# Pool-engine initialisation of the scan's staging buffers before the state-space layers

A Trainium2 kernel in raw Bass, reviewed for correctness before it was run.

## The reference

~~~python
import numpy as np
import jax
import jax.numpy as jnp
def _softmax(x, axis=-1):
    return jax.nn.softmax(x, axis=axis)
def _gelu(x):
    return jax.nn.gelu(x, approximate=True)
def _silu(x):
    return jax.nn.silu(x)
def _sigmoid(x):
    return jax.nn.sigmoid(x)
def _layernorm(x, axis=-1, eps=1e-05):
    m = jnp.mean(x, axis=axis, keepdims=True)
    v = jnp.var(x, axis=axis, keepdims=True)
    return (x - m) / jnp.sqrt(v + eps)
def _scatter_add(tgt, idx, src, axis=0):
    return tgt.at[idx].add(src)
def _segment_sum(src, seg, n):
    return jax.ops.segment_sum(src, seg, n)
kernel_name = 'mk_cond_resid_d4_seqx_r4_2d7332'
def setup_inputs(seed: int=0):
    np.random.seed(seed)
    _w = jnp.asarray
    def _rec_inputs():
        import jax
        import jax.numpy as jnp
        _rk = jax.random.key(seed)
        x = 7.22e-05 + 1 * jax.random.normal(jax.random.fold_in(_rk, 1), (64, 64, 256), jnp.float32)
        _lenS = 64 - jax.random.randint(jax.random.fold_in(_rk, 7), (64,), 0, max(1, 64 // 4) + 1, jnp.int32)
        _lenS2 = 64 - jax.random.randint(jax.random.fold_in(_rk, 8), (64,), 0, max(1, 64 // 4) + 1, jnp.int32)
        cond_2048 = 0.997298 + 0.498944 * jax.random.normal(jax.random.fold_in(_rk, 11), (64, 512), jnp.float32)
        return (x, cond_2048)
    x, cond_2048 = _rec_inputs()
    def _L0_cond_setup():
        import jax, jax.numpy as jnp
        import numpy as np
        EPS_IN = 1e-05
        EPS_DM = 1e-08
        def _dcoef(weight, style):
            return jax.lax.rsqrt(jnp.einsum('oi,bi->bo', jnp.square(weight), jnp.square(style)) + EPS_DM)
        key = jax.random.key(seed)
        ks = jax.random.split(key, 7)
        B, S, H = (8, 256, 256)
        lim = 1.0 / np.sqrt(H)
        u = lambda k, shp: jax.random.uniform(k, shp, jnp.float32, -lim, lim)
        return {'x': jax.random.normal(ks[0], (B, S, H), jnp.float32), 'q_weight': u(ks[1], (H, H)), 'k_weight': u(ks[2], (H, H)), 'v_weight': u(ks[3], (H, H)), 'w_weight': u(ks[4], (H, H)), 'u_weight': u(ks[5], (H, H)), 'styles': jax.random.normal(ks[6], (B, 2 * H), jnp.float32) * 0.5 + 1.0, 'num_heads': 16}
    _L0_cond_all = _L0_cond_setup()
    _L0_cond_in = {k: v for k, v in _L0_cond_all.items() if k in ('q_weight', 'k_weight', 'v_weight', 'w_weight', 'u_weight')}
    del _L0_cond_all
    def _L1_cond_setup():
        import jax, jax.numpy as jnp
        import numpy as np
        EPS_IN = 1e-05
        EPS_DM = 1e-08
        def _dcoef(weight, style):
            return jax.lax.rsqrt(jnp.einsum('oi,bi->bo', jnp.square(weight), jnp.square(style)) + EPS_DM)
        key = jax.random.key(seed)
        ks = jax.random.split(key, 7)
        B, S, H = (8, 256, 256)
        lim = 1.0 / np.sqrt(H)
        u = lambda k, shp: jax.random.uniform(k, shp, jnp.float32, -lim, lim)
        return {'x': jax.random.normal(ks[0], (B, S, H), jnp.float32), 'q_weight': u(ks[1], (H, H)), 'k_weight': u(ks[2], (H, H)), 'v_weight': u(ks[3], (H, H)), 'w_weight': u(ks[4], (H, H)), 'u_weight': u(ks[5], (H, H)), 'styles': jax.random.normal(ks[6], (B, 2 * H), jnp.float32) * 0.5 + 1.0, 'num_heads': 16}
    _L1_cond_all = _L1_cond_setup()
    _L1_cond_in = {k: v for k, v in _L1_cond_all.items() if k in ('q_weight', 'k_weight', 'v_weight', 'w_weight', 'u_weight')}
    del _L1_cond_all
    def _L2_cond_setup():
        import jax, jax.numpy as jnp
        import numpy as np
        B, S, D_MODEL, D_INNER, D_STATE = (4, 1024, 256, 512, 16)
        key = jax.random.key(seed)
        ks = jax.random.split(key, 12)
        inp = {'x': jax.random.normal(ks[0], (B, S, D_MODEL), jnp.float32), 't_emb': jax.random.normal(ks[1], (B, D_INNER), jnp.float32), 'W_in': jax.random.normal(ks[2], (2 * D_INNER, D_MODEL), jnp.float32) * 0.02, 'W_conv': jax.random.normal(ks[3], (D_INNER, 1, 4), jnp.float32) * 0.1, 'b_conv': jnp.zeros((D_INNER,), jnp.float32), 'ln_g': jnp.ones((D_INNER,), jnp.float32), 'ln_b': jnp.zeros((D_INNER,), jnp.float32), 'W_xproj': jax.random.normal(ks[4], (3 * D_STATE, D_INNER), jnp.float32) * 0.02, 'W_dt': jax.random.normal(ks[5], (D_STATE, D_STATE), jnp.float32) * 0.01, 'b_dt': jax.random.uniform(ks[6], (D_STATE,), jnp.float32) * 0.1, 'A_log': jax.random.normal(ks[7], (D_STATE,), jnp.float32) * 0.1, 'D': jnp.ones((D_INNER,), jnp.float32) * 0.1, 'W_out': jax.random.normal(ks[8], (D_MODEL, D_INNER), jnp.float32) * 0.02}
        return inp
    _L2_cond_all = _L2_cond_setup()
    _L2_cond_in = {k: v for k, v in _L2_cond_all.items() if k in ('W_in', 'W_conv', 'b_conv', 'ln_g', 'ln_b', 'W_xproj', 'W_dt', 'b_dt', 'A_log', 'D', 'W_out')}
    del _L2_cond_all
    def _L3_cond_setup():
        import jax, jax.numpy as jnp
        import numpy as np
        B, S, D_MODEL, D_INNER, D_STATE = (4, 1024, 256, 512, 16)
        key = jax.random.key(seed)
        ks = jax.random.split(key, 12)
        inp = {'x': jax.random.normal(ks[0], (B, S, D_MODEL), jnp.float32), 't_emb': jax.random.normal(ks[1], (B, D_INNER), jnp.float32), 'W_in': jax.random.normal(ks[2], (2 * D_INNER, D_MODEL), jnp.float32) * 0.02, 'W_conv': jax.random.normal(ks[3], (D_INNER, 1, 4), jnp.float32) * 0.1, 'b_conv': jnp.zeros((D_INNER,), jnp.float32), 'ln_g': jnp.ones((D_INNER,), jnp.float32), 'ln_b': jnp.zeros((D_INNER,), jnp.float32), 'W_xproj': jax.random.normal(ks[4], (3 * D_STATE, D_INNER), jnp.float32) * 0.02, 'W_dt': jax.random.normal(ks[5], (D_STATE, D_STATE), jnp.float32) * 0.01, 'b_dt': jax.random.uniform(ks[6], (D_STATE,), jnp.float32) * 0.1, 'A_log': jax.random.normal(ks[7], (D_STATE,), jnp.float32) * 0.1, 'D': jnp.ones((D_INNER,), jnp.float32) * 0.1, 'W_out': jax.random.normal(ks[8], (D_MODEL, D_INNER), jnp.float32) * 0.02}
        return inp
    _L3_cond_all = _L3_cond_setup()
    _L3_cond_in = {k: v for k, v in _L3_cond_all.items() if k in ('W_in', 'W_conv', 'b_conv', 'ln_g', 'ln_b', 'W_xproj', 'W_dt', 'b_dt', 'A_log', 'D', 'W_out')}
    del _L3_cond_all
    return {'x': x, 'cond_2048': cond_2048, 'L0_cond_q_weight': _L0_cond_in['q_weight'], 'L0_cond_k_weight': _L0_cond_in['k_weight'], 'L0_cond_v_weight': _L0_cond_in['v_weight'], 'L0_cond_w_weight': _L0_cond_in['w_weight'], 'L0_cond_u_weight': _L0_cond_in['u_weight'], 'L1_cond_q_weight': _L1_cond_in['q_weight'], 'L1_cond_k_weight': _L1_cond_in['k_weight'], 'L1_cond_v_weight': _L1_cond_in['v_weight'], 'L1_cond_w_weight': _L1_cond_in['w_weight'], 'L1_cond_u_weight': _L1_cond_in['u_weight'], 'L2_cond_W_in': _L2_cond_in['W_in'], 'L2_cond_W_conv': _L2_cond_in['W_conv'], 'L2_cond_b_conv': _L2_cond_in['b_conv'], 'L2_cond_ln_g': _L2_cond_in['ln_g'], 'L2_cond_ln_b': _L2_cond_in['ln_b'], 'L2_cond_W_xproj': _L2_cond_in['W_xproj'], 'L2_cond_W_dt': _L2_cond_in['W_dt'], 'L2_cond_b_dt': _L2_cond_in['b_dt'], 'L2_cond_A_log': _L2_cond_in['A_log'], 'L2_cond_D': _L2_cond_in['D'], 'L2_cond_W_out': _L2_cond_in['W_out'], 'L3_cond_W_in': _L3_cond_in['W_in'], 'L3_cond_W_conv': _L3_cond_in['W_conv'], 'L3_cond_b_conv': _L3_cond_in['b_conv'], 'L3_cond_ln_g': _L3_cond_in['ln_g'], 'L3_cond_ln_b': _L3_cond_in['ln_b'], 'L3_cond_W_xproj': _L3_cond_in['W_xproj'], 'L3_cond_W_dt': _L3_cond_in['W_dt'], 'L3_cond_b_dt': _L3_cond_in['b_dt'], 'L3_cond_A_log': _L3_cond_in['A_log'], 'L3_cond_D': _L3_cond_in['D'], 'L3_cond_W_out': _L3_cond_in['W_out']}
def reference(x, cond_2048, L0_cond_q_weight, L0_cond_k_weight, L0_cond_v_weight, L0_cond_w_weight, L0_cond_u_weight, L1_cond_q_weight, L1_cond_k_weight, L1_cond_v_weight, L1_cond_w_weight, L1_cond_u_weight, L2_cond_W_in, L2_cond_W_conv, L2_cond_b_conv, L2_cond_ln_g, L2_cond_ln_b, L2_cond_W_xproj, L2_cond_W_dt, L2_cond_b_dt, L2_cond_A_log, L2_cond_D, L2_cond_W_out, L3_cond_W_in, L3_cond_W_conv, L3_cond_b_conv, L3_cond_ln_g, L3_cond_ln_b, L3_cond_W_xproj, L3_cond_W_dt, L3_cond_b_dt, L3_cond_A_log, L3_cond_D, L3_cond_W_out):
    import jax
    import jax.numpy as jnp
    def _L0_cond_ref(x, q_weight, k_weight, v_weight, w_weight, u_weight, styles, num_heads):
        import jax, jax.numpy as jnp
        import numpy as np
        EPS_IN = 1e-05
        EPS_DM = 1e-08
        def _dcoef(weight, style):
            return jax.lax.rsqrt(jnp.einsum('oi,bi->bo', jnp.square(weight), jnp.square(style)) + EPS_DM)
        B, S, H = x.shape
        nh = num_heads
        d = H // nh
        scale = jnp.asarray(d, x.dtype) ** (-0.5)
        s1 = styles[:, :H]
        s2 = styles[:, H:]
        x = x * s1[:, None, :]
        mu = jnp.mean(x, axis=-1, keepdims=True)
        var = jnp.mean(jnp.square(x - mu), axis=-1, keepdims=True)
        x = (x - mu) * jax.lax.rsqrt(var + EPS_IN)
        q_dc = _dcoef(q_weight, s1)
        k_dc = _dcoef(k_weight, s1)
        v_dc = _dcoef(v_weight, s1)
        w_dc = _dcoef(w_weight, s2)
        u_dc = _dcoef(u_weight, s2)
        def heads(t):
            return t.reshape(B, S, nh, d).transpose(0, 2, 1, 3)
        q = heads(jnp.einsum('bsh,oh->bso', x, q_weight) * q_dc[:, None, :])
        k = heads(jnp.einsum('bsh,oh->bso', x, k_weight) * k_dc[:, None, :])
        v_flat = jnp.einsum('bsh,oh->bso', x, v_weight) * v_dc[:, None, :] * s2[:, None, :]
        skip = v_flat
        v = heads(v_flat)
        attn = jnp.einsum('bhqd,bhkd->bhqk', q, k) * scale
        attn = jax.nn.softmax(attn, axis=-1)
        out = jnp.einsum('bhqk,bhkd->bhqd', attn, v).transpose(0, 2, 1, 3).reshape(B, S, H)
        out = jnp.einsum('bsh,oh->bso', out, w_weight) * w_dc[:, None, :]
        skip = jnp.einsum('bsh,oh->bso', skip, u_weight) * u_dc[:, None, :]
        return out + skip
    def _L1_cond_ref(x, q_weight, k_weight, v_weight, w_weight, u_weight, styles, num_heads):
        import jax, jax.numpy as jnp
        import numpy as np
        EPS_IN = 1e-05
        EPS_DM = 1e-08
        def _dcoef(weight, style):
            return jax.lax.rsqrt(jnp.einsum('oi,bi->bo', jnp.square(weight), jnp.square(style)) + EPS_DM)
        B, S, H = x.shape
        nh = num_heads
        d = H // nh
        scale = jnp.asarray(d, x.dtype) ** (-0.5)
        s1 = styles[:, :H]
        s2 = styles[:, H:]
        x = x * s1[:, None, :]
        mu = jnp.mean(x, axis=-1, keepdims=True)
        var = jnp.mean(jnp.square(x - mu), axis=-1, keepdims=True)
        x = (x - mu) * jax.lax.rsqrt(var + EPS_IN)
        q_dc = _dcoef(q_weight, s1)
        k_dc = _dcoef(k_weight, s1)
        v_dc = _dcoef(v_weight, s1)
        w_dc = _dcoef(w_weight, s2)
        u_dc = _dcoef(u_weight, s2)
        def heads(t):
            return t.reshape(B, S, nh, d).transpose(0, 2, 1, 3)
        q = heads(jnp.einsum('bsh,oh->bso', x, q_weight) * q_dc[:, None, :])
        k = heads(jnp.einsum('bsh,oh->bso', x, k_weight) * k_dc[:, None, :])
        v_flat = jnp.einsum('bsh,oh->bso', x, v_weight) * v_dc[:, None, :] * s2[:, None, :]
        skip = v_flat
        v = heads(v_flat)
        attn = jnp.einsum('bhqd,bhkd->bhqk', q, k) * scale
        attn = jax.nn.softmax(attn, axis=-1)
        out = jnp.einsum('bhqk,bhkd->bhqd', attn, v).transpose(0, 2, 1, 3).reshape(B, S, H)
        out = jnp.einsum('bsh,oh->bso', out, w_weight) * w_dc[:, None, :]
        skip = jnp.einsum('bsh,oh->bso', skip, u_weight) * u_dc[:, None, :]
        return out + skip
    def _L2_cond_ref(x, t_emb, W_in, W_conv, b_conv, ln_g, ln_b, W_xproj, W_dt, b_dt, A_log, D, W_out):
        import jax, jax.numpy as jnp
        import numpy as np
        B, S, D_MODEL, D_INNER, D_STATE = (4, 1024, 256, 512, 16)
        d_inner = W_conv.shape[0]
        d_state = A_log.shape[0]
        xr, gate = jnp.split(x @ W_in.T, 2, axis=-1)
        xr = xr + t_emb[:, None, :]
        xc = jax.lax.conv_general_dilated(xr.transpose(0, 2, 1), W_conv, (1,), [(3, 0)], feature_group_count=d_inner, dimension_numbers=('NCH', 'OIH', 'NCH')) + b_conv[None, :, None]
        xc = jax.nn.silu(xc).transpose(0, 2, 1)
        mu = xc.mean(-1, keepdims=True)
        var = xc.var(-1, keepdims=True)
        xn = (xc - mu) / jnp.sqrt(var + 1e-05) * ln_g + ln_b
        Bm, Cm, dt = jnp.split(xn @ W_xproj.T, 3, axis=-1)
        dt = jnp.tanh(dt @ W_dt.T + b_dt) * 0.01
        A = -jnp.tanh(A_log)
        Ad = 1.0 + dt * A
        Bd = Bm * jnp.minimum(jnp.linalg.norm(xn, axis=-1, keepdims=True), 1.0)
        h0 = jnp.zeros((xn.shape[0], d_state, d_inner), xn.dtype)
        def step(h, inputs):
            ad, bd, xt, ct = inputs
            h = jnp.clip(h * ad[:, :, None] + bd[:, :, None] * xt[:, None, :], -10.0, 10.0)
            yt = jnp.einsum('bd,bdh->bh', ct, h)
            return (h, yt)
        _, ys = jax.lax.scan(step, h0, (Ad.transpose(1, 0, 2), Bd.transpose(1, 0, 2), xn.transpose(1, 0, 2), Cm.transpose(1, 0, 2)))
        y = ys.transpose(1, 0, 2) + D * xn
        return y * jax.nn.silu(gate) @ W_out.T
    def _L3_cond_ref(x, t_emb, W_in, W_conv, b_conv, ln_g, ln_b, W_xproj, W_dt, b_dt, A_log, D, W_out):
        import jax, jax.numpy as jnp
        import numpy as np
        B, S, D_MODEL, D_INNER, D_STATE = (4, 1024, 256, 512, 16)
        d_inner = W_conv.shape[0]
        d_state = A_log.shape[0]
        xr, gate = jnp.split(x @ W_in.T, 2, axis=-1)
        xr = xr + t_emb[:, None, :]
        xc = jax.lax.conv_general_dilated(xr.transpose(0, 2, 1), W_conv, (1,), [(3, 0)], feature_group_count=d_inner, dimension_numbers=('NCH', 'OIH', 'NCH')) + b_conv[None, :, None]
        xc = jax.nn.silu(xc).transpose(0, 2, 1)
        mu = xc.mean(-1, keepdims=True)
        var = xc.var(-1, keepdims=True)
        xn = (xc - mu) / jnp.sqrt(var + 1e-05) * ln_g + ln_b
        Bm, Cm, dt = jnp.split(xn @ W_xproj.T, 3, axis=-1)
        dt = jnp.tanh(dt @ W_dt.T + b_dt) * 0.01
        A = -jnp.tanh(A_log)
        Ad = 1.0 + dt * A
        Bd = Bm * jnp.minimum(jnp.linalg.norm(xn, axis=-1, keepdims=True), 1.0)
        h0 = jnp.zeros((xn.shape[0], d_state, d_inner), xn.dtype)
        def step(h, inputs):
            ad, bd, xt, ct = inputs
            h = jnp.clip(h * ad[:, :, None] + bd[:, :, None] * xt[:, None, :], -10.0, 10.0)
            yt = jnp.einsum('bd,bdh->bh', ct, h)
            return (h, yt)
        _, ys = jax.lax.scan(step, h0, (Ad.transpose(1, 0, 2), Bd.transpose(1, 0, 2), xn.transpose(1, 0, 2), Cm.transpose(1, 0, 2)))
        y = ys.transpose(1, 0, 2) + D * xn
        return y * jax.nn.silu(gate) @ W_out.T
    x = x + _L0_cond_ref(x, L0_cond_q_weight, L0_cond_k_weight, L0_cond_v_weight, L0_cond_w_weight, L0_cond_u_weight, cond_2048, 16)
    x = x + _L1_cond_ref(x, L1_cond_q_weight, L1_cond_k_weight, L1_cond_v_weight, L1_cond_w_weight, L1_cond_u_weight, cond_2048, 16)
    x = x + _L2_cond_ref(x, cond_2048, L2_cond_W_in, L2_cond_W_conv, L2_cond_b_conv, L2_cond_ln_g, L2_cond_ln_b, L2_cond_W_xproj, L2_cond_W_dt, L2_cond_b_dt, L2_cond_A_log, L2_cond_D, L2_cond_W_out)
    x = x + _L3_cond_ref(x, cond_2048, L3_cond_W_in, L3_cond_W_conv, L3_cond_b_conv, L3_cond_ln_g, L3_cond_ln_b, L3_cond_W_xproj, L3_cond_W_dt, L3_cond_b_dt, L3_cond_A_log, L3_cond_D, L3_cond_W_out)
    return x
_drawn_inputs = setup_inputs
def setup_inputs(seed=0):
    import zlib
    import numpy as np
    out = dict(_drawn_inputs(seed))
    spreads = {'L2_cond_b_conv': (0.0, 0.1),
     'L2_cond_ln_g': (1.0, 0.2),
     'L2_cond_ln_b': (0.0, 0.1),
     'L2_cond_D': (0.10000000149011612, 0.6),
     'L3_cond_b_conv': (0.0, 0.1),
     'L3_cond_ln_g': (1.0, 0.2),
     'L3_cond_ln_b': (0.0, 0.1),
     'L3_cond_D': (0.10000000149011612, 0.6)}
    factors = {'L2_cond_W_dt': 64.0,
     'L2_cond_b_dt': 64.0,
     'L2_cond_A_log': 34.325,
     'L3_cond_W_dt': 64.0,
     'L3_cond_b_dt': 61.369,
     'L3_cond_A_log': 28.627}
    for name, (base, spread) in spreads.items():
        noise = np.random.default_rng([zlib.crc32(name.encode()), seed]).standard_normal(out[name].shape)
        drawn = base * np.exp(spread * noise) if base else spread * noise
        out[name] = jnp.asarray(drawn.astype(out[name].dtype))
    for name, factor in factors.items():
        out[name] = (out[name] * factor).astype(out[name].dtype)
    return out
~~~

## The kernel before

This version failed with a data race:

~~~text
RaceCondition: Serialization hazard (Pool instruction with Q7 core 6 writing SBUF partitions 96-111 then Pool instruction with Q7 core 0 writing SBUF partitions 96-111): the earlier instruction is Pool instruction #93 and engine Pool is only synchronized with Pool instructions through #90 when the current instruction issues; two Q7 cores both reading, or both writing, the same 16 SBUF partitions at the same time can corrupt data and hang the Pool engine (seen on trn2 hardware). Make the Pool engine wait for the earlier instruction's completion before it issues the current one.
Earlier instruction:
I-1122 :  PL Memset out=[dt.float32@Ub0_set:[[2176, 128], [1, 2176]]] mode=Const constant=0  update:S[scan_set]++1
Current instruction:
I-1123 :  PL Memset out=[dt.bfloat16@Uw_set+393216:[[4096, 1], [1, 4096]]] mode=Const constant=16672  update:S[scan_set]++1
~~~

Parts that the change does not touch are left out, as marked.

~~~python
import math
import numpy as np
import concourse.bass as bass
from concourse import mybir
from contextlib import ExitStack
B, S, H, DI, N = 64, 64, 256, 512, 16
HEADS = 16
HD = H // HEADS
P = 128
GB = P // N
G = B // GB
TOK = GB * S
HC, DC = H // P, DI // P
TT = TOK // P
LAYERS = 2
QW = 4
PASSES = G // QW
CH = 4
CHUNKS = S // CH
PARTS = 3
SPREAD = 4
XROWS = SPREAD * PARTS * GB
CROW = XROWS
KROWS = CROW + 1
LANE = 32
XB, XT = 4, 2
HALVES = S // XT
ONE_PAIR = 1.0 + 0x3F80 / 2 ** 23
STRIP = (2 * CH - 1) * GB
MID = (CH - 1) * GB
NB = N + 1
CLIP = 10.0
EPS_IN, EPS_DM = 1e-5, 1e-8
TABLES = PARTS * PARTS + 2 * QW
SSM_LOADS = 6
LN_EXP_SET = 6
LEAST = 1e-18
def cond_resid_kernel(nc, xT, condT, attw, win, wconv, chan, wxp, wdt, dtv, wout, dskip,
                      ident_d, spread_d, fold_d, masks_d, rowmask_d, out):
    f32, bf16 = mybir.dt.float32, mybir.dt.bfloat16
    ALU, ACT, AX = mybir.AluOpType, mybir.ActivationFunctionType, mybir.AxisListType
    ds = bass.ds
    def scratch(name, shape, dt):
        return nc.dram_tensor(name, shape, dt, kind="Internal").ap()
# ... lines 45 to 52 left out
    with es:
        es.enter_context(nc.allow_non_contiguous_dma(reason="a few short columns for each group"))
        def sem(name):
            return es.enter_context(nc.semaphore(name))
        def sb(name, shape, dt=f32, where=None):
            return (where or es).enter_context(nc.sbuf_tensor(name, shape, dt))
        PS = es.enter_context(nc.psum_tensor("PS", [P, 8, 512], f32))
        X = sb("X", [P, G, HC, TOK])
# ... lines 61 to 75 left out
        W = sb("W", [P, 5, HC, H], where=att)
# ... lines 77 to 117 left out
        Dsk = sb("Dsk", [P, DC, 1], where=ssm)
        Uw = sb("Uw", [P, 2, QW, CH, GB, N], bf16, where=ssm)
        By = sb("By", [P, 2, CH, QW, STRIP], bf16, where=ssm)
        Wy = sb("Wy", [P, 2, QW, CH * CH * GB], where=ssm)
# ... lines 122 to 160 left out
        R = sb("R", [P, QW, DI], where=scan)
# ... lines 162 to 205 left out
        passed = sem("wait_passed")
        set_r = sem("scan_set")
        pad_r = sem("pads_set")
        one_r = sem("ones_rows_set")
# ... lines 210 to 212 left out
            ("inputs_staged", "decay_staged", "outputs_staged", "w_ready", "q_ready2", "R_ready", "q_used", "y_ready", "end_q")]
        y_out = [sem("y_out0"), sem("y_out1")]
        tab_zero = sem("table_zeroed")
        po_in = [sem("post_in0"), sem("post_in1")]
        po_mm, yf_r, yg_r, o_mm, po_done = [sem(n) for n in
            ("yturn_mm", "y_sum", "y_gated", "out_mm", "post_done")]
        fin = sem("final")
        turn_bank = (4, 6, 4, 6, 4, 0, 4, 0)
        USED, READY, KEPT, W0 = 16, 20, 2, 32
        Y_STORES = PASSES * (CHUNKS // 2) * 16
        TV_STORES = 2 * PARTS
        PICK = 4 * 16
        XQ = PARTS * 16
        block = es.enter_context(nc.Block())
        def alone(eng):
            eng.sem_inc(passed, 1)
        def words(t):
            return t.reshape([P, math.prod(t.shape[1:])]).bitcast(f32)[:, :]
        def early_half(m, r):
            return m[:, r, :, :].rearrange("p j (e k) -> p j e k", k=S)[:, :, 0:4, :]
        def late_half(m, r):
            return m[:, r, :, :].rearrange("p j (e k) -> p j e k", k=S)[:, :, 4:8, :]
        def diag_of(m, h):
            v = m[:, h, :, :].rearrange("p g (u r) -> p g u r", r=GB)
            return v[:, :, 0:CH * CH:CH + 1, :]
        @block.sync
        def _(sp):
            sp.dma_start(cond[:, :, :], condT).then_inc(cond_in, 16)
            sp.dma_start(Wl[:, 0:5, :, :], attw[0]).then_inc(w_in[0], 16)
            sp.dma_start(masks[:, :], masks_d).then_inc(ld, 16)
            sp.dma_start(ident[:, :], ident_d).then_inc(ld, 16)
            sp.dma_start(Wl[:, 5:10, :, :], attw[1]).then_inc(w_in[1], 16)
            sp.dma_start(X[:, 0, :, :], xT[:, 0]).then_inc(x_in[0], 16)
            sp.dma_start(X[:, 1:G, :, :], xT[:, 1:G]).then_inc(x_in[1], 16)
            sp.dma_start(spread[:, :, :], spread_d).then_inc(ld, 16)
            sp.dma_start(fold[:, :], fold_d).then_inc(ld, 16)
            sp.dma_start(rowmask[:, :], rowmask_d).then_inc(ld, 16)
            sp.wait_ge(w_use, LAYERS)
            def load_front(n):
                for dst, src in ((Win, win), (Wc, wconv), (Ch, chan), (Wx, wxp)):
                    sp.dma_start(dst[:, :, :], src[ds(n, 1)].rearrange("a p c o -> p (a c) o")).then_inc(sw_in, 16)
                for dst, src in ((Wdt, wdt), (dtp, dtv)):
                    sp.dma_start(dst[:, :], src[ds(n, 1)].rearrange("a p o -> (a p) o")).then_inc(sw_in, 16)
            load_front(0)
            sp.wait_ge(x_done, LAYERS * G + 1)
            sp.wait_ge(set_r, 4)
            with sp.Fori(0, LAYERS) as l:
                sp.wait_ge(po_done, l * G + 1)
                for dst, src in ((Wo, wout), (Dsk, dskip)):
                    sp.dma_start(dst[:, :, :], src[ds(l, 1)].rearrange("a p c o -> p (a c) o")).then_inc(so_in, 16)
                def store_gate(n, g):
                    sp.wait_ge(sg_r, n * DC + DC)
                    sp.dma_start(sg_d[ds(g, 1)].rearrange("a p c t -> p (a c) t"), sg[:, :, :]).then_inc(sg_st, 16)
                def store_x(it, g):
                    sp.wait_ge(xf_r, it * DC + DC)
                    sp.dma_start(xn_d[ds(g, 1)].rearrange("a p c t -> p (a c) t"), z[:, :, :]).then_inc(xf_st, 16)
                def store_scan(it, g):
                    sp.wait_ge(C_r, it + 1)
                    sp.wait_ge(am_r, it + 1)
                    alone(sp)
                    def halves(dst, src, done):
                        for b in range(2):
                            sp.dma_start(dst.rearrange("a (j b) n t -> (a j) b n t", b=2)[:, b], src[:, b * S:(b + 1) * S]).then_inc(done, 16)
                    halves(cc_d[ds(g, 1)], Cn, pick_st)
                    halves(a_d[ds(g, 1)], am, pick_st)
                    sp.wait_ge(tv_s, it * 4 + 4)
                    alone(sp)
                    for i in range(PARTS):
                        halves(bpart_d[ds(g, 1), i], tvp[:, i, :], tv_st)
                    sp.wait_ge(xh_r, it * TT + TT)
                    sp.wait_ge(xmi_r, it * TT + TT)
                    sp.wait_ge(xlo_r, it * TT + TT)
                    alone(sp)
                    for j, src in enumerate((xh, xmi, xlo)):
                        sp.dma_start(xpart_d[ds(g, 1), j].rearrange("a (k b) (t c) -> (a b t) k c", k=TT, c=DI),
                                     src[:, :, :]).then_inc(xq_st, 16)
                def stored(groups):
                    n = l * G + groups + 1
                    for landed, dmas in ((pick_st, 4), (tv_st, TV_STORES), (xq_st, 3)):
                        sp.wait_ge(landed, n * (16 * dmas))
                        alone(sp)
                def load_tables(ps):
                    Ub, Cc, At = pass_tables[ps]
                    q0 = ps * QW
                    for i in range(PARTS):
                        for j in range(PARTS):
                            r0 = SPREAD * j * GB + i
                            sp.dma_start(Ub[r0:r0 + SPREAD * (GB - 1) + 1:SPREAD, :, :, :].rearrange("b g n t -> b g (n t)"),
                                         bpart_d[q0:q0 + QW, i, :, 0:NB, :].rearrange("g b n t -> b g (n t)")).then_inc(tab_in[ps], 16)
                    for dst, src in ((Cc, cc_d), (At, a_d)):
                        for g in range(QW):
                            sp.dma_start(dst[:, g, :], src[q0 + g, :, 0:N, :]).then_inc(tab_in[ps], 16)
                def load_x(ps, k):
                    for i in range(PARTS):
                        sp.dma_start(xq[i:XROWS:SPREAD, k % XB, :, :, :].rearrange("p g t c -> p g (t c)"),
                                     xpart_d[ps * QW:ps * QW + QW, :, :, k * (XT * DI):(k + 1) * (XT * DI)]
                                     .rearrange("g j b f -> (j b) g f")).then_inc(xq_in[k % XB], 16)
                def store_y(ps, ck):
                    sp.wait_ge(dv_y, (l * PASSES + ps) * CHUNKS + ck + 1 + KEPT)
                    sp.dma_start(y_d[ck, ps * QW:ps * QW + QW].rearrange("g r c -> (g r) c"), ys[:, ck % 2, :]).then_inc(y_out[ck % 2], 16)
                def load_y(g, u):
                    for b2 in range(2):
                        sp.dma_start(yt[b2 * S:(b2 + 1) * S, u, :, :],
                                     y_d[:, ds(g, 1)].rearrange("k a (t j b) c -> b k t (a j) c", t=CH, b=2)[b2]).then_inc(po_in[u], 16)
                def load_gate(g, u):
                    sp.dma_start(xnp[:, u, :, :], xn_d[ds(g, 1)].rearrange("a p c t -> p (a c) t")).then_inc(po_in[u], 16)
                    sp.dma_start(sgp[:, u, :, :], sg_d[ds(g, 1)].rearrange("a p c t -> p (a c) t")).then_inc(po_in[u], 16)
                store_gate(l * G, 0)
                with sp.Fori(0, QW) as g:
                    store_x(l * G + g, g)
                    store_gate(l * G + g + 1, g + 1)
                    store_scan(l * G + g, g)
                stored(QW)
                load_tables(0)
                with sp.Fori(QW, G - 1) as g:
                    store_x(l * G + g, g)
                    store_gate(l * G + g + 1, g + 1)
                    store_scan(l * G + g, g)
                store_x(l * G + G - 1, G - 1)
                sp.wait_ge(one_r, l + 1)
                for k in range(XB):
                    load_x(0, k)
                store_scan(l * G + G - 1, G - 1)
                stored(G)
                sp.wait_ge(tab_zero, l + 2)
                load_tables(1)
                for ps in range(PASSES):
                    pi = l * PASSES + ps
                    def y_done(n):
                        sp.wait_ge(pe_yq, pi * (2 * S) + 2 * n + USED)
                    for c2 in range(CHUNKS // 2):
                        for s8 in range(4):
                            n = 8 * c2 + 2 * s8 + 1
                            if c2 + 1 < CHUNKS // 2 or ps + 1 < PASSES or s8 < 2:
                                y_done(n)
                            if c2 + 1 < CHUNKS // 2:
                                load_x(ps, 4 * c2 + s8 + XB)
                            elif ps + 1 < PASSES:
                                load_x(ps + 1, s8)
                            elif s8 == 0:
                                alone(sp)
                                for h in range(2):
                                    sp.wait_ge(y_out[h], l * Y_STORES + Y_STORES // PASSES + 16)
                                    alone(sp)
                                load_y(0, 0)
                            elif s8 == 1:
                                load_y(1, 1)
                            if s8 == 0 and (c2 or ps):
                                store_y(ps - (c2 == 0), (2 * c2 - 1) % CHUNKS)
                            if s8 == 2:
                                store_y(ps, 2 * c2)
                        if ps + 1 == PASSES and c2 == 0:
                            sp.wait_ge(sg_st, l * (16 * G) + 16 * G + 16)
                            sp.wait_ge(xf_st, l * (16 * G) + 16 * G + 16)
                            alone(sp)
                        if ps + 1 == PASSES and c2 in (1, 2):
                            load_gate(c2 - 1, c2 - 1)
                        if ps + 1 == PASSES and c2 == 3:
                            load_front(l * -1 + 1)
                store_y(PASSES - 1, CHUNKS - 1)
                for h in range(2):
                    sp.wait_ge(y_out[h], l * Y_STORES + Y_STORES + 16)
                    alone(sp)
                with sp.Fori(0, G // 2 - 1) as g2:
                    for u in range(2):
                        sp.wait_ge(yg_r, (l * G + g2 * 2 + u) * DC + DC)
                        load_gate(g2 * 2 + u + 2, u)
                        load_y(g2 * 2 + u + 2, u)
            with sp.Fori(0, G) as g:
                sp.wait_ge(po_done, g + (LAYERS - 1) * G + 2)
                sp.dma_start(out[:, ds(g, 1)], X[:, ds(g, 1), :, :]).then_inc(fin, 16)
            sp.wait_ge(sw_in, (LAYERS + 1) * (16 * SSM_LOADS))
            sp.wait_ge(fin, 16 * G)
        @block.gpsimd
        def _(pl):
            pl.memset(ones_h[:, :], 1.0 / H).then_inc(cst, 1)
            pl.memset(ones_d[:, :], 1.0 / DI).then_inc(cst, 1)
            pl.memset(ones_n[:, :], 1.0).then_inc(cst, 1)
            for n, value in enumerate((EPS_IN, 4 * EPS_IN, EPS_DM)):
                pl.memset(eps[:, n:n + 1], value).then_inc(cst, 1)
            pl.wait_ge(cst, 6)
            with pl.Fori(0, LAYERS) as l:
                with pl.Fori(0, G) as g:
                    it = l * G + g
                    pl.wait_ge(v_r, it * 2 + 2)
                    pl.wait_ge(tab_r, l * 2 + 2)
                    pl.tensor_tensor(vsc[:, :, :].rearrange("p c (b t) -> p c b t", t=S), vTd[:, :, :, 0, :],
                                     vs_t[:, ds(l * HC, HC), ds(g * GB, GB)].unsqueeze(3).broadcast_to([P, HC, GB, S]),
                                     ALU.mult).then_inc(vs_r, 1)
                    for r in range(2):
                        pl.wait_ge(rcp_r, it * 2 + r + 1)
                        pl.tensor_tensor(late_half(pn, r), late_half(ex, r), rs[:, r, :].rearrange("p (j e) -> p j e", j=4)[:, :, 4:8]
                                         .unsqueeze(3).broadcast_to([P, 4, 4, S]), ALU.mult).then_inc(pn_r, 1)
                    pl.wait_ge(t2_r, it * 2 + 2)
                    pl.tensor_tensor(t3[:, :, :], X[:, ds(g, 1), :, :].rearrange("p a c t -> p (a c) t"), t2[:, :, :],
                                     ALU.add).then_inc(t3_r, 1)
            pl.wait_ge(x_done, LAYERS * G + 1)
            for buf in (words(By), Wy[:, :, :, :],
                        words(pass_tables[0][0])):
                pl.memset(buf, 0.0).then_inc(set_r, 1)
            pl.memset(Uw[CROW:KROWS, :, :, :, :, :], CLIP).then_inc(set_r, 1)
            pl.wait_ge(set_r, 4)
            alone(pl)
            pl.sem_inc(tab_zero, 1)
            with pl.Fori(0, LAYERS) as l:
                pl.wait_ge(po_done, l * G + 1)
                alone(pl)
                def last_parts(it):
                    pl.wait_ge(xq_st, it * 48 + 48)
                    for k in range(TT):
                        pl.wait_ge(xmi_r, it * TT + k + 1)
                        pl.tensor_tensor(xlo[:, k, :], xr1[:, k, :], xmi[:, k, :], ALU.subtract).then_inc(xlo_r, 1)
                def stage(ps, c2, h):
                    Ub, Cc, At = pass_tables[ps]
                    cn = (l * PASSES + ps) * CHUNKS + c2 * 2 + h
                    s0 = c2 * (2 * CH) + h * CH
                    pl.wait_ge(pe_w, cn * (QW * CH) - 2 * QW * CH + QW * CH + W0)
                    alone(pl)
                    for w in range(QW):
                        pl.tensor_tensor(Uw[0:XROWS, h, w, :, :, :],
                                         Ub[0:XROWS, w, 0:N, ds(s0, CH)].rearrange("p n t -> p t n").unsqueeze(2).broadcast_to([XROWS, CH, GB, N]),
                                         rowmask[0:XROWS, :].unsqueeze(1).unsqueeze(3).broadcast_to([XROWS, CH, GB, N]),
                                         ALU.mult).then_inc(pl_u, 1)
                    pl.wait_ge(ac_r, cn * (QW * CH) - 2 * QW * CH + QW * CH + READY)
                    alone(pl)
                    pl.tensor_copy(Ast[:, h, :, :], At[:, :, ds(s0, CH)]).then_inc(pl_a, 1)
                    pl.wait_ge(pe_yq, cn * (2 * CH) - 2 * (2 * CH) + 2 * CH + USED)
                    alone(pl)
                    pl.tensor_tensor(By[0:XROWS, h, :, :, MID:MID + GB],
                                     Ub[0:XROWS, :, N:NB, ds(s0, CH)].rearrange("p g o t -> p t g o").broadcast_to([XROWS, CH, QW, GB]),
                                     rowmask[0:XROWS, :].unsqueeze(1).unsqueeze(1).broadcast_to([XROWS, CH, QW, GB]),
                                     ALU.mult).then_inc(pl_y, 1)
                    pl.tensor_tensor(diag_of(Wy, h), Cc[:, :, ds(s0, CH)].unsqueeze(3).broadcast_to([P, QW, CH, GB]),
                                     bmask.unsqueeze(1).unsqueeze(1).broadcast_to([P, QW, CH, GB]),
                                     ALU.mult).then_inc(pl_y, 1)
                with pl.Fori(0, G - 1) as g:
                    last_parts(l * G + g)
                pl.wait_ge(xlo_r, l * (G * TT) + (G - 1) * TT)
                pl.wait_ge(zc_r, l * (G * DC) + G * DC)
                alone(pl)
                pl.memset(words(xq), ONE_PAIR).then_inc(one_r, 1)
                pl.wait_ge(tab_in[0], l * (16 * TABLES) + 16 * TABLES)
                alone(pl)
                for h in range(2):
                    stage(0, 0, h)
                last_parts(l * G + G - 1)
                pl.wait_ge(xlo_r, l * (G * TT) + G * TT)
                pl.wait_ge(xq_st, l * (G * 48) + G * 48 + 48)
                pl.wait_ge(sg_st, l * (16 * G) + 16 * G + 16)
                pl.wait_ge(xf_st, l * (16 * G) + 16 * G + 16)
                alone(pl)
                pl.memset(words(pass_tables[1][0]), 0.0).then_inc(tab_zero, 1)
                with pl.Fori(1, CHUNKS // 2) as c2:
                    for h in range(2):
                        stage(0, c2, h)
                pl.wait_ge(tab_in[1], l * (16 * TABLES) + 16 * TABLES)
                alone(pl)
                with pl.Fori(0, CHUNKS // 2) as c2:
                    for h in range(2):
                        stage(1, c2, h)
        @block.scalar
        def _(act):
            def logarithm_set():
                act.add_instruction(mybir.InstLoadActFuncSet(name=nc.get_next_instruction_name(), act_func_set_id=LN_EXP_SET))
            logarithm_set()
            act.wait_ge(cond_in, 16)
            act.wait_ge(cst, 6)
            act.activation(condsq[:, :, :], cond[:, :, :], ACT.Square).then_inc(csq_r, 1)
            for l in range(LAYERS):
                act.wait_ge(w_in[l], 16)
                act.activation(Wsq[:, l * 5:l * 5 + 5, :, :], Wl[:, l * 5:l * 5 + 5, :, :], ACT.Square).then_inc(wsq_r, 1)
            act.wait_ge(dco_e, LAYERS * 2)
            act.activation(dlg[:, :, :], dsq[:, :, :], ACT.Ln, bias=eps[:, 2:3]).then_inc(dlg_r, 1)
            act.wait_ge(dlg_r, 1)
            act.activation(dco[:, :, :, :].rearrange("p w c b -> p (w c b)"), dlg[:, :, :].rearrange("p l f -> p (l f)"), ACT.Exp,
                           scale=-0.5).then_inc(dco_g, 1)
            act.wait_ge(ld, 16 * 5)
            with act.Fori(0, LAYERS) as l:
                def squares(n):
                    act.wait_ge(xm_r, n + 1)
                    act.activation(sq[:, :, :], xm[:, :, :], ACT.Square).then_inc(sq_r, 1)
                def deviation(n):
                    act.wait_ge(var_r, n + 1)
                    act.activation(rstd[:, :], PS[:, 7, :], ACT.Ln, bias=eps[:, 0:1]).then_inc(rg_r, 1)
                    act.wait_ge(rg_r, n * 2 + 1)
                    act.activation(rstd[:, :], rstd[:, :], ACT.Exp, scale=-0.5).then_inc(rg_r, 1)
                def keys(n):
                    for c in range(HC):
                        act.wait_ge(k_mm, n * 2 + c + 1)
                        for e in range(2):
                            act.activation(kz[:, c, e, :], PS[:, 6 + c, :], ACT.Copy, scale=par[e]).then_inc(k_r, 1)
                def values(n):
                    for c in range(HC):
                        act.wait_ge(v_mm, n * 2 + c + 1)
                        act.activation(vTd[:, c, :, :, :],
                                       PS[:, 6 + c, :].rearrange("p (b t) -> p b t", t=S).unsqueeze(2).broadcast_to([P, GB, 2, S]),
                                       ACT.Copy).then_inc(v_r, 1)
                def turned(it, r):
                    for k in range(4 * r, 4 * r + 4):
                        act.wait_ge(pt_mm, it * 8 + k + 1)
                        if k >= 4:
                            act.wait_ge(av_mm, it * 8 + k - 3)
                        act.activation(pT[:, k % 4, :, :].rearrange("p j q -> p (j q)"), PS[:, turn_bank[k], :], ACT.Copy).then_inc(pt_r, 1)
                def body(it, ahead):
                    def by_parity(b2):
                        act.wait_ge(vt_mm, it * 4 + b2 + 1)
                        for e in range(2):
                            act.activation(vbd[:, 2 * b2:2 * b2 + 2, :, e, :].rearrange("p b h d -> p (b h) d"),
                                           PS[:, 4 + b2 % 2, :].rearrange("p (m e d) -> p m e d", e=2, d=HD)[:, :, e, :],
                                           ACT.Copy, scale=masks[:, 2 + e:3 + e]).then_inc(vbd_r, 1)
                    by_parity(0)
                    by_parity(1)
                    act.wait_ge(sub_r, it * 2 + 1)
                    act.activation(ex[:, 0, :, :], ex[:, 0, :, :], ACT.Exp).then_inc(exp_r, 1)
                    if ahead:
                        squares(it + 1)
                    by_parity(2)
                    by_parity(3)
                    if ahead:
                        deviation(it + 1)
                    turned(it, 0)
                    act.wait_ge(sub_r, it * 2 + 2)
                    act.activation(ex[:, 1, :, :], ex[:, 1, :, :], ACT.Exp).then_inc(exp_r, 1)
                    if ahead:
                        keys(it + 1)
                    turned(it, 1)
                    if ahead:
                        values(it + 1)
                squares(l * G)
                deviation(l * G)
                keys(l * G)
                values(l * G)
                with act.Fori(0, G - 1) as g:
                    body(l * G + g, True)
                body(l * G + G - 1, False)
            act.wait_ge(x_done, LAYERS * G + 1)
            act.sem_inc(y_out[0], 16)
            act.sem_inc(y_out[1], 16)
            act.sem_inc(sg_st, 16)
            act.sem_inc(xf_st, 16)
            act.sem_inc(pick_st, PICK)
            act.sem_inc(tv_st, TV_STORES * 16)
            act.sem_inc(xq_st, 48)
            with act.Fori(0, LAYERS) as l:
                act.wait_ge(sw_in, l * (16 * SSM_LOADS) + 16 * SSM_LOADS)
                act.wait_ge(po_done, l * G + 1)
                alone(act)
                act.activation(tA[:, :], dtp[:, 1:2], ACT.Tanh).then_inc(tA_r, 1)
                def tap(n):
                    for m in range(DC):
                        act.wait_ge(xp_r, n * DC + m + 1)
                        act.activation(acc[:, m, :].rearrange("p (b t) -> p b t", t=S), xp[:, m, :, 3:3 + S], ACT.Identity,
                                       scale=Wc[:, m, 3:4], bias=Ch[:, m, 0:1]).then_inc(acc_r, 1)
                def gate_tanh(n):
                    for m in range(DC):
                        act.wait_ge(g_mm, n * DC + m + 1)
                        act.wait_ge(z_r, n * DC + m + 1)
                        act.activation(th[:, m, :], PS[:, m, :], ACT.Tanh, scale=0.5).then_inc(sgt_r, 1)
                def conv_tanh(n):
                    for m in range(DC):
                        act.wait_ge(cv_r, n * (3 * DC) + 2 * DC + m + 1)
                        act.activation(th[:, m, :], acc[:, m, :], ACT.Tanh, scale=0.5).then_inc(th_r, 1)
                def mean(n):
                    act.wait_ge(zs_mm, n + 1)
                    act.activation(mus[:, :], PS[:, 4, 0:P], ACT.Copy).then_inc(mu_r, 1)
                def squares(n):
                    for m in range(DC):
                        act.wait_ge(zc_r, n * DC + m + 1)
                        act.activation(zq[:, m, :], z[:, m, :], ACT.Square).then_inc(zq_r, 1)
                def body(it, ahead):
                    logarithm_set()
                    if ahead:
                        tap(it + 1)
                    act.wait_ge(zv_mm, it + 1)
                    act.activation(zlg[:, :], PS[:, 4, 0:P], ACT.Ln, bias=eps[:, 1:2]).then_inc(zg_r, 1)
                    act.wait_ge(zg_r, it * 2 + 1)
                    act.activation(zr[:, :], zlg[:, :], ACT.Exp, scale=-0.5).then_inc(zg_r, 1)
                    for m in range(DC):
                        act.wait_ge(xg_r, it * DC + m + 1)
                        act.activation(z[:, m, :], z[:, m, :], ACT.Identity, bias=Ch[:, m, 2:3]).then_inc(xf_r, 1)
                    for m in range(DC):
                        act.wait_ge(xf_r, it * DC + m + 1)
                        act.activation(zq[:, m, :], z[:, m, :], ACT.Square).then_inc(x2_r, 1)
                    if ahead:
                        conv_tanh(it + 1)
                        gate_tanh(it + 1)
                    act.wait_ge(xw_mm, it + 1)
                    act.activation(dts[:, :], PS[:, 6, 2 * P:3 * P], ACT.Copy).then_inc(dts_r, 1)
                    act.wait_ge(pick_st, it * PICK + PICK)
                    act.activation(Cn[:, :], PS[:, 6, P:2 * P], ACT.Copy, scale=-1.0).then_inc(C_r, 1)
                    act.wait_ge(dt2_mm, it + 1)
                    act.activation(dtt[:, :], PS[:, 4, 0:P], ACT.Tanh, bias=dtp[:, 0:1]).then_inc(dtt_r, 1)
                    logarithm_set()
                    act.wait_ge(n2_r, it + 1)
                    act.activation(n4[:, :], n2[:, :], ACT.Ln).then_inc(ng_r, 1)
                    act.wait_ge(ng_r, it * 2 + 1)
                    act.activation(mn[:, :], n4[:, :], ACT.Exp, scale=-0.5).then_inc(ng_r, 1)
                    act.wait_ge(xq_st, it * 48 + 48)
                    for k in range(TT):
                        act.wait_ge(xt_mm, it * TT + k + 1)
                        act.activation(xh[:, k, :], PS[:, k, :], ACT.Copy).then_inc(xh_r, 1)
# ... lines 614 to 628 left out
                def clamp(pi, c2, first):
                    for h in range(2):
# ... lines 631 to 634 left out
                        for t in range(CH):
                            for w in range(QW):
                                act.wait_ge(dv_q, cn * (QW * CH) + QW * t + w + 1 + QW)
                                act.activation(R[:, w, :], q[:, t % 2, w, :], ACT.Relu,
                                               scale=Ast[:, h, w, t:t + 1], bias=CLIP).then_inc(ac_r, 1)
                with act.Fori(0, PASSES) as ps:
                    pi = l * PASSES + ps
# ... lines 642 to 645 left out
        def _(pe):
# ... lines 647 to 776 left out
            with pe.Fori(0, LAYERS) as l:
# ... lines 778 to 860 left out
                def inputs(pi, c2, s8):
# ... lines 862 to 869 left out
                    for w in range(QW):
                        pe.wait_ge(dv_q, pi * (QW * S) + n * QW + w + 1)
                        pe.matmul(PS[:, w, :], Uw[0:KROWS, h, w, t, :, :].rearrange("p b n -> p (b n)"),
                                  xq[0:KROWS, hb, w, s8 % XT, :], start=True, stop=True).then_inc(pe_w, 1)
                def y_of(pi, c2, s8, last=False, spare=None):
                    n = c2 * 8 + s8
# ... lines 876 to 938 left out
        def _(v):
# ... lines 940 to 1065 left out
            with v.Fori(0, LAYERS) as l:
# ... lines 1067 to 1166 left out
                def step(pi, c2, s8, first):
                    n = c2 * 8 + s8
                    for w in range(QW):
                        v.wait_ge(pe_w, pi * (QW * S) + n * QW + w + 1 + W0)
                        if first and s8 == 0:
                            if w == 0:
                                v.wait_ge(pe_yq, pi * (2 * S) - 4 + USED)
                            v.tensor_scalar(q[:, 0, w, :], PS[:, w, :], -1.0, CLIP, ALU.mult, ALU.add).then_inc(dv_q, 1)
                            continue
                        v.wait_ge(ac_r, pi * (QW * S) + n * QW - QW + w + 1 + READY)
                        if w % 2 == 0 and first and s8 < 3:
                            v.wait_ge(pe_yq, pi * (2 * S) - 2 + USED)
                        elif w % 2 == 0:
                            v.wait_ge(pe_yq, pi * (2 * S) + n * 2 - 6 + w // 2 + 1 + USED)
                        v.scalar_tensor_tensor(out=q[:, s8 % 2, w, :], in0=R[:, w, :], scalar=2 * CLIP, in1=PS[:, w, :],
                                               op0=ALU.min, op1=ALU.subtract).then_inc(dv_q, 1)
                def keep_y(pi, ck, h):
# ... lines 1184 to 1193 left out
                for ps in range(PASSES):
# ... lines 1195 to 1198 left out
                    for p in range(2):
                        v.wait_ge(ac_r, pi * (QW * S) + QW * S - QW + 2 * p + 2 + READY)
                        v.tensor_scalar(R[:, 2 * p:2 * p + 2, :], R[:, 2 * p:2 * p + 2, :], 2 * CLIP, -CLIP, ALU.min, ALU.add).then_inc(ep_q, 1)
                keep_y(l * PASSES + PASSES - 1, CHUNKS - 1, 1)
                def gated(it, n2, u):
# ... lines 1204 to 1227 left out
def kernel(**inputs):
# ... lines 1229 to 1235 left out
    def lanes(v):
        return np.tile(np.pad(v, (0, LANE - N)), TT)
# ... lines 1238 to 1268 left out
    for name in ("xT", "condT", "attw", "win", "wconv", "chan", "wxp", "wdt", "dtv", "wout", "dskip", "ident", "spread", "fold", "masks", "rowmask"):
        arr = np.ascontiguousarray(arrays[name])
        feed[f"in_{name}"] = arr
        args.append(nc.dram_tensor(f"in_{name}", arr.shape, mybir.dt.from_np(arr.dtype), kind="ExternalInput").ap())
    args.append(nc.dram_tensor("out_x", (P, G, HC, TOK), mybir.dt.float32, kind="ExternalOutput").ap())
# ... lines 1274 to 1277 left out
~~~

## The change

Before the two scan layers, the Pool engine clears `By`, `Wy` and the first pass's table, and fills the constant row of `Uw`. That row, number 96, holds `CLIP`. It meets a row of ones in `xq`, so each input matmul delivers its product plus 10 and the clamp can run on a shifted state. The earlier one-partition memset put a different Q7 core on partitions that the preceding memset was still writing. The fill now covers all of `Uw` from partition 0, so each core stays on its own partitions, and the staging code overwrites rows 0 to 95 before they are used.

~~~diff
--- before.py
+++ after.py
@@ -409,9 +409,9 @@
             pl.wait_ge(x_done, LAYERS * G + 1)
             for buf in (words(By), Wy[:, :, :, :],
                         words(pass_tables[0][0])):
                 pl.memset(buf, 0.0).then_inc(set_r, 1)
-            pl.memset(Uw[CROW:KROWS, :, :, :, :, :], CLIP).then_inc(set_r, 1)
+            pl.memset(Uw[:, :, :, :, :, :], CLIP).then_inc(set_r, 1)
             pl.wait_ge(set_r, 4)
             alone(pl)
             pl.sem_inc(tab_zero, 1)
             with pl.Fori(0, LAYERS) as l:
~~~

## The check

The check is the build for the chip, then a run in the instruction-level simulator with its race detector on. The run must end, and the outputs must be finite and agree with the reference within bounds. The ways it can end:

A. it passes
B. a data race: two accesses to the same memory (SBUF, PSUM or DRAM) that nothing orders, a PSUM bank conflict among them
C. a semaphore race: a wait that different increments can meet, or an increment or clear that is not ordered with a wait and can change what the wait sees
D. deadlock or hang: instructions wait on each other for ever, whether the build finds the cycle, the simulator stops, or the run times out
E. NaN or inf turns up in an output or on the way
F. wrong values: finite, but they differ from the reference by more than the check allows
G. a read of memory that was never written or still holds another tile's data, or an access out of bounds
H. the build refuses the kernel: no space, an operand or instruction that the hardware rules do not allow, or a check of the builder such as low-precision accumulation
I. the chip stops the program with an error

## The review, before the run

**Pool against Pool, the reported hazard.** The old output began at partition 96 and covered one partition, so core 0 served partitions 96-111 while core 6 could still be writing them for `words(pass_tables[0][0])`. The Trainium skill's GPSIMD Engine Reference says consecutive Pool instructions are no barrier between cores. `pl.memset(Uw[:, :, :, :, :, :], CLIP)` starts at partition 0 with 128 partitions, so core k writes 16k to 16k+15, as in the three memsets before it. The Pool operands shown after it also start at 0: `Uw[0:XROWS...]`, `Ub[0:XROWS...]`, `rowmask[0:XROWS, :]`, `words(xq)` and the full `xlo`, `Ast` and `Wy`. No second shifted start is visible.

**The larger footprint.** `Uw` holds 2·4·4·8·16 = 4096 bf16 per partition, on all 128 partitions. It may reuse attention memory. `pl.wait_ge(x_done, LAYERS * G + 1)` comes first, and the full-height `By` and `Wy` memsets rely on the same wait. The Pool instruction numbers in the report fit 16 completed attention trips. `load_front(0)` runs earlier but writes only weight buffers.

**Constant row.** XROWS = 4·3·8 = 96, CROW = 96 and KROWS = 97. `stage` writes only rows 0 to 95 of `Uw`, so row 96 keeps 10.0 through both layers. That value is exact in bf16; the report's constant 16672 is 0x4120.

**Overwritten rows.** Rows 0 to 95 now start at 10.0 instead of unwritten. Each `stage` call fills all of `Uw[0:XROWS, h, w]` for four w. Each h is staged before the first chunk that reads it, so no stale 10.0 should reach a product. Rows 97 to 127 are outside `Uw[0:KROWS...]`.

**Partner operand.** `ONE_PAIR` is 0x3F803F80, two bf16 ones. `load_x` writes rows `i:XROWS:SPREAD` for i = 0..2, so row 96 and each fourth row keep 1.0. In those fourth rows `Ub` is zero, since the nine table loads use the same i, so they add nothing. `sp.wait_ge(one_r, l + 1)` precedes `load_x`.

**Semaphores.** `set_r` receives 3 + 1 = 4; Pool and SP both wait for 4. The edit leaves the count unchanged. `tab_in` gets 9 + 8 = 17 loads per pass, which equals TABLES. `tab_zero` reaches l + 2 after each layer's memset.

**Reuse of `Uw`.** `stage` waits for `pe_w` at (cn−1)·16 + 32. With the 32 offset, chunk cn−2 has been consumed before its slot is rewritten.

**`q` and `R`.** At step n, `q` slot n%2 held q[n−2], which yields y[n−3]; the wait 2n−6+w//2+1 fits. At a pass start, −4 and −2 fit y[61] and y[62]. `R` is read by the last y of a pass and then overwritten by ACT in the next. The ordering wait should be among the lines left out at the head of `clamp`, so it cannot be closed here.

**Deadlock.** SP waits for `one_r` after `store_x(G−1)`. Pool's memset needs only its first (G−1)·TT subtractions and `zc_r`, neither of which depends on SP's later work. `stage(0, 0, h)` needs tables already loaded.

**Numerics.** With R = 10−h and PS = 10 + u/a, the update `min(R, 20) − PS`, scaled by a, plus 10, then Relu, gives 10−(a·h+u) clamped below. The first step `−PS + 10` matches h = 0. Rounding near 10 is about 1e-6 per step over 64 steps. The sign of the staged table is set in code not shown.

**Least trusted.** The scan had not run in the preceding attempt, so the elided `clamp` waits and the memory shared by `xq` and the front-end buffers, guarded only by `zc_r` and `xlo_r`, carry the remaining risk.

A 73%, B 11%, C 3%, D 3%, E 1%, F 6%, G 1%, H 1%, I 1%.

Forecast: A.

## The result

The version passed the check. It also gave the right result on a Trainium2 chip.

## Why

**The hazard of the earlier run.** The race report names the memset of `Ub0_set` on 128 partitions and then the one-partition memset of `Uw`. Its element offset 393216 is 96 · 4096, which is row 96. In the first memset core 6 writes partitions 96-111. The second starts at 96, so the report gives partitions 96-111 to core 0.

Both are Pool instructions in program order, but Pool was synchronized only through #90. The first wait on `set_r` comes after all four memsets. The Trainium skill's GPSIMD Engine Reference states that a core may begin the next Pool instruction while other cores still finish the last.

**What the edit changes.** `pl.memset(Uw[:, :, :, :, :, :], CLIP)` starts at partition 0 and spans 128, so core k writes 16k to 16k+15. The three memsets before it cover the same partitions. Each group of 16 partitions therefore stays with one core, and no extra wait is needed. The passing run, with this as its only edit, confirms it.

**Later Pool writes to `Uw`.** `stage` writes `Uw[0:XROWS, h, w, :, :, :]`, again from partition 0, so cores 0 to 5 keep their partitions. `pl.wait_ge(set_r, 4)` stands before that loop, and the count is still three plus one.

**Values in the wider fill.** XROWS is 4 · 3 · 8 = 96 and KROWS is 97. The matmul reads `Uw[0:KROWS, ...]`. Row 96 must be 10.0, and rows 0 to 95 must be staged data.

`stage` writes all 96 rows for four w and for the given h, and `stage(0, 0, h)` runs for both h first. It covers the fourth rows that carry no part, too. There `Ub` keeps its zero, because `load_tables` uses only i = 0, 1, 2 with a stride of `SPREAD`. Rows 97 to 127 hold 10.0, but no code shown reads them.

**The constant row across both layers.** `Uw` is filled once, before the layer loop, and nothing shown writes row 96 afterwards. Its partner row in `xq` is set in every layer by `pl.memset(words(xq), ONE_PAIR)`. `load_x` writes `i:XROWS:SPREAD`, which stops short of row 96. The product is 10 · 1, so PSUM carries the shift that `bias=CLIP` and `2 * CLIP` expect.

**Memory under the larger footprint.** The fill now touches 8 KiB in each of 128 partitions. `pl.wait_ge(x_done, LAYERS * G + 1)` precedes it. In the passing run the race detector found no earlier user of those bytes left unordered.

**Slips that would have broken it (not run).**
- Moving the fill, with its increment, below the first `stage` call would leave `set_r` at 3, and Pool and SP, which both wait for 4 before their layer loops, would wait for ever.
- Leaving row 95 out of `stage` would now also give finite wrong values. With the narrow fill, had it waited for the memset before it, that row of `Uw` would have been left unwritten, and its read would be ending G.
- Filling `Uw[2 * LANE:KROWS]` would again start at a shifted partition and put other cores on groups that may still be being written.

**Not settled.** The runs do not show whether `Uw` shares bytes with attention buffers. A wait for the third `set_r` increment before the narrow memset follows the report's advice and should also have worked, but was not run.

## On a chip

This version also gave the right result on a Trainium2 chip, so little is left open beyond timings that this run did not meet. The race report says the former overlap can corrupt data and hang the Pool engine on trn2; that the new fill cannot meet that overlap rests on the code's partition ranges and the GPSIMD page of the Trainium skill.

## The review in hindsight

The forecast was right. The deciding step was reading the core assignment from the start partition: the review took core 0 on partitions 96-111 from the report, then showed that a start at 0 gives core k the range 16k to 16k+15. It also checked the side effect of the wider fill by setting XROWS = 96 against the rows that `stage` rewrites.

One step was not worked out: "The Pool instruction numbers in the report fit 16 completed attention trips." The shown Pool compute instructions come to 6 memsets, 16 · 4 in the attention loop and 3 memsets, which is 73. The report says #93, so its count includes something else, which the review did not account for. The ordering argument rested on the `x_done` wait in any case, so the conclusion stood.

## What to carry to other kernels

For back-to-back Pool instructions, compare start partitions as well as addresses: the race report here fired on two different tensors because a shifted start put another core on the same 16 partitions. Check that memsets and elementwise instructions with no wait between them share no bytes that either writes and start at the same partition, as in this passing version, or that a wait or an explicit drain puts the later one behind the earlier one's completion; an instruction that moves data across partitions needs its own check. When a constant fill is widened for this purpose, check that every extra row that is read is overwritten first, since an omission can then show as finite wrong values.
